# A change to a kernel

A Trainium2 kernel in raw Bass. Each change is traced through the code before it is run; then its result is given, and at the end why.

## The inputs

From the reference program:

~~~python
kernel_name = 'mk_adj_ffn_d1_adj_r2_e1c610'
_drawn_inputs = setup_inputs
def setup_inputs(seed: int=0):
    np.random.seed(seed)
    _w = jnp.asarray
    def _rec_inputs():
        import jax
        import jax.numpy as jnp
        _gk = jax.random.key(seed)
        x = -0.0002928 + 1 * jax.random.normal(jax.random.fold_in(_gk, 1), (3327, 256), jnp.float32)
        _a = jax.random.bernoulli(jax.random.fold_in(_gk, 2), 0.00480914, (3327, 3327))
        adj = _a
        return (x, adj)
    x, adj = _rec_inputs()
    def _L0_gnn_setup():
        import jax, jax.numpy as jnp
        import numpy as np
        N = 4096
        D = 256
        NEG = -1e+30
        key = jax.random.key(seed)
        ks = jax.random.split(key, 5)
        neuron_states = jax.random.normal(ks[0], (N, D), dtype=jnp.float32)
        adjacency = jax.random.bernoulli(ks[1], 0.05, (N, N))
        Wq = jax.random.normal(ks[2], (D, D), dtype=jnp.float32) / np.sqrt(D)
        Wk = jax.random.normal(ks[3], (D, D), dtype=jnp.float32) / np.sqrt(D)
        Wv = jax.random.normal(ks[4], (D, D), dtype=jnp.float32) / np.sqrt(D)
        return {'neuron_states': neuron_states, 'adjacency': adjacency, 'Wq': Wq, 'Wk': Wk, 'Wv': Wv}
    _L0_gnn_all = _L0_gnn_setup()
    _L0_gnn_in = {k: v for k, v in _L0_gnn_all.items() if k in ('Wq', 'Wk', 'Wv')}
    del _L0_gnn_all
    def _L0_ffn_setup():
        import jax, jax.numpy as jnp
        import numpy as np
        E = 64
        K = 2
        CAP = 256
        H = 256
        FFN = 1024
        B, S = (8, 2048)
        key = jax.random.key(seed)
        ks = jax.random.split(key, 6)
        hidden_states = jax.random.normal(ks[0], (B, S, H), dtype=jnp.float32)
        router_w = jax.random.normal(ks[1], (E, H), dtype=jnp.float32) * (0.01 / np.sqrt(H))
        w1 = jax.random.normal(ks[2], (FFN, H), dtype=jnp.float32) * (1.0 / np.sqrt(H))
        b1 = jnp.zeros((FFN,), dtype=jnp.float32)
        w2 = jax.random.normal(ks[3], (H, FFN), dtype=jnp.float32) * (1.0 / np.sqrt(FFN))
        b2 = jnp.zeros((H,), dtype=jnp.float32)
        return {'hidden_states': hidden_states, 'router_w': router_w, 'w1': w1, 'b1': b1, 'w2': w2, 'b2': b2}
    _L0_ffn_all = _L0_ffn_setup()
    _L0_ffn_in = {k: v for k, v in _L0_ffn_all.items() if k in ('router_w', 'w1', 'b1', 'w2', 'b2')}
    del _L0_ffn_all
    return {'x': x, 'adj': adj, 'L0_gnn_Wq': _L0_gnn_in['Wq'], 'L0_gnn_Wk': _L0_gnn_in['Wk'], 'L0_gnn_Wv': _L0_gnn_in['Wv'], 'L0_ffn_router_w': _L0_ffn_in['router_w'], 'L0_ffn_w1': _L0_ffn_in['w1'], 'L0_ffn_b1': _L0_ffn_in['b1'], 'L0_ffn_w2': _L0_ffn_in['w2'], 'L0_ffn_b2': _L0_ffn_in['b2']}
def setup_inputs(seed=0):
    import zlib
    import numpy as np
    out = dict(_drawn_inputs(seed))
    spreads = {'L0_ffn_b1': (0.0, 0.8), 'L0_ffn_b2': (0.0, 2.0)}
    factors = {'L0_ffn_router_w': 26.008, 'L0_ffn_w1': 4.132, 'L0_ffn_w2': 3.698}
    for name, (base, spread) in spreads.items():
        noise = np.random.default_rng([zlib.crc32(name.encode()), seed]).standard_normal(out[name].shape)
        drawn = base * np.exp(spread * noise) if base else spread * noise
        out[name] = jnp.asarray(drawn.astype(out[name].dtype))
    for name, factor in factors.items():
        out[name] = (out[name] * factor).astype(out[name].dtype)
    return out
~~~

## The kernel

This version passes the check below. Parts that the changes do not touch are left out, as marked.

~~~python
from contextlib import ExitStack
import concourse.bass as bass
from concourse import mybir
ACT = mybir.ActivationFunctionType
ALU = mybir.AluOpType
AX = mybir.AxisListType
F32 = mybir.dt.float32
F32R = mybir.dt.float32r
BF16 = mybir.dt.bfloat16
U8 = mybir.dt.uint8
P = 128
EPS = 1e-5
CAPACITY = 256
NO_EDGE = -1e30
BIG = 3e38
def ds(start, size):
    return bass.ds(start, size)
def at_least(engine, semaphore, value):
    if not isinstance(value, int) or value > 0:
        engine.wait_ge(semaphore, value)
def build(nc, x, edges, Wq, Wk, WvT, router_wT, w1T_in, b1, w2T_in, b2, out):
    N, D = x.shape
    E = router_wT.shape[1]
    F = w1T_in.shape[1]
    TILES = N // P
    BLOCKS = TILES // 2
    KEYS = TILES * P
    KC = D // P
    B = 2 * P
    CHUNK = 512
    CH = (KEYS + CHUNK - 1) // CHUNK
    FT = F // P
    FP = FT // 2
    VW = D + 2
    HEAD = 2 * CHUNK
    assert TILES == 2 * BLOCKS and BLOCKS > 3 and D == 256 and F % B == 0
    def width(g):
        return min(CHUNK, KEYS - g * CHUNK)
    with ExitStack() as ctx:
        def sb(name, shape, dt):
            return ctx.enter_context(nc.sbuf_tensor(name, shape, dt))
        def sem(name):
            return ctx.enter_context(nc.semaphore(name))
        GROUPS = [(0, 4), (4, 10), (10, 18), (18, TILES)]
        tokens = sb("tokens", [P, TILES * D], F32)
        xnT_hi = sb("xnT_hi", [P, KC, KEYS], F32R)
        xnT_lo = sb("xnT_lo", [P, KC, KEYS], F32R)
        v_hi = sb("v_hi", [P, TILES * VW], F32R)
        v_lo = sb("v_lo", [P, TILES * VW], F32R)
# ... lines 50 to 54 left out
        qT_hi = sb("qT_hi", [P, KC, B], F32R)
        qT_lo = sb("qT_lo", [P, KC, B], F32R)
        a_hi = sb("a_hi", [P, KC, D], F32R)
        a_lo = sb("a_lo", [P, KC, D], F32R)
        xhat = sb("xhat", [P, 2, D], F32)
# ... lines 60 to 63 left out
        ident = sb("ident", [P, P], F32)
        before = sb("before", [P, P], BF16)
# ... lines 66 to 68 left out
        stats = sb("stats", [P, TILES * 6], F32)
        mean1 = sb("mean1", [P, TILES], F32)
        rstd1 = sb("rstd1", [P, TILES], F32)
        mean2 = sb("mean2", [P, TILES], F32)
        rstd2 = sb("rstd2", [P, TILES], F32)
        gates = sb("gates", [P, TILES], F32)
        tmp1 = sb("tmp1", [P, TILES], F32)
        tmp2 = sb("tmp2", [P, TILES], F32)
        chunk_max = sb("chunk_max", [P, 2, CH], F32)
        row_max = sb("row_max", [P, 2], F32)
        minus_max = sb("minus_max", [P, 2], F32)
        has_edge = sb("has_edge", [P, 2], F32)
# ... lines 81 to 100 left out
        wvT_hi = probsT_hi[:, 0, :].rearrange("p (k d) -> p k d", k=KC)
        wvT_lo = probsT_lo[:, 0, :].rearrange("p (k d) -> p k d", k=KC)
# ... lines 103 to 112 left out
        def bank(name):
            return ctx.enter_context(nc.psum_tensor(name, [P, CHUNK], F32))
        score_ps = [bank(f"score_ps{i}") for i in range(2)]
        turn_ps = [bank(f"turn_ps{i}") for i in range(2)]
# ... lines 117 to 119 left out
        qT_ps = q_ps[:].rearrange("p (k b) -> p k b", k=KC)
# ... lines 121 to 128 left out
        x_in = [sem(f"x_in{i}") for i in range(len(GROUPS))]
        edges_in = sem("edges_in")
        consts_made = sem("consts_made")
        zeroed = sem("zeroed")
        v_columns_made = sem("v_columns_made")
        a_ready = sem("a_ready")
        a_hi_out = sem("a_hi_out")
        a_split = sem("a_split")
        stats_made = sem("stats_made")
        ln_seq = sem("ln_seq")
        var1_ready = sem("var1_ready")
        rstd1_ready = sem("rstd1_ready")
        xn_ready = sem("xn_ready")
        xn_turned = sem("xn_turned")
        stage_hi = sem("stage_hi")
        stage_split = sem("stage_split")
        stage_kept = sem("stage_kept")
        xn_kept = sem("xn_kept")
        v_ready = sem("v_ready")
        v_hi_out = sem("v_hi_out")
        v_split = sem("v_split")
# ... lines 150 to 194 left out
        waited_apart = sem("waited_apart")
        FINISH_STEPS, ROUTE_STEPS, GATE_STEPS = 5, 9, 3
        block = ctx.enter_context(nc.Block())
        def wait_apart(engine, semaphore, value):
            at_least(engine, semaphore, value)
            engine.sem_inc(waited_apart, 1)
        def tile_of(m):
            return ds(m * D, D)
        @block.sync
        def _(sp):
            for (first_tile, end), landed in zip(GROUPS, x_in):
                sp.dma_start(tokens[:, first_tile * D:end * D].rearrange("p (t d) -> p t d", d=D),
                             x[first_tile * P:end * P].rearrange("(t p) d -> p t d", p=P)).then_inc(landed, 16)
            def load_edges(n):
                wait_apart(sp, mask_ready, n)
                sp.dma_start(edges_sb[:], edges[ds(n * P, P)]).then_inc(edges_in, 16)
            load_edges(0)
            with sp.Fori(1, TILES) as n:
# ... lines 213 to 224 left out
        def _(pool):
            g = nc.gpsimd
            g.memset(ident[:], 0.0).then_inc(zeroed, 1)
            g.memset(before[:], 0.0).then_inc(zeroed, 1)
            g.memset(ones[:], 1.0).then_inc(consts_made, 1)
            g.memset(minus_half[:], -0.5).then_inc(consts_made, 1)
            pool.wait_ge(zeroed, 2)
            g.affine_select(out=ident[:], in_=ident[:], compare_op=ALU.not_equal, fill=1.0, base=0,
                            pattern=[[-1, P]], channel_multiplier=1).then_inc(consts_made, 1)
            g.affine_select(out=before[:], in_=before[:], compare_op=ALU.is_ge, fill=1.0, base=0,
                            pattern=[[-1, P]], channel_multiplier=1).then_inc(consts_made, 1)
            g.iota(rev[:], pattern=[[-1, E]], base=E, channel_multiplier=0,
                   allow_small_or_imprecise_dtypes=True).then_inc(consts_made, 1)
            pool.wait_ge(consts_made, 5)
            def power(i):
                cols = slice(*GROUPS[i])
                pool.wait_ge(var1_ready, i + 1)
                g.tensor_tensor(rstd1[:, cols], rstd1[:, cols], minus_half[:, cols], ALU.pow) \
                    .then_inc(rstd1_ready, 1)
            power(0)
            for i, (first_tile, end) in enumerate(GROUPS):
                if i + 1 < len(GROUPS):
                    power(i + 1)
                with pool.Fori(first_tile // 2, end // 2) as b:
                    for t in range(2):
                        m = 2 * b + t
                        pool.wait_ge(stage_split, m + 1)
                        g.tensor_copy(xnT_lo[:, :, ds(m * P, P)], qT_lo[:, :, t * P:(t + 1) * P]) \
                            .then_inc(stage_kept, 1)
            with pool.Fori(0, TILES) as m:
                pool.wait_ge(var2_ready, m + 1)
                g.tensor_tensor(rstd2[:, ds(m, 1)], var_eps[:], minus_half[:, 0:1], ALU.pow) \
                    .then_inc(rstd2_ready, 1)
        @block.tensor
        def _(pe):
            def split_product(out_ps, lhs, rhs, start, stop):
                pe.matmul(out_ps, lhs[0], rhs[0], start=start, stop=False)
                pe.matmul(out_ps, lhs[0], rhs[1], start=False, stop=False)
                return pe.matmul(out_ps, lhs[1], rhs[0], start=False, stop=stop)
            pe.wait_ge(weights_in, 16 * 4)
            pe.wait_ge(consts_made, 5)
            for m in range(KC):
                for k in range(KC):
                    mm = pe.matmul(qT_ps[:, m], wnat[:, 0, k, m * P:(m + 1) * P], wnat[:, 1, k],
                                   start=(k == 0), stop=(k == KC - 1))
            mm.then_inc(a_ready, 1)
            def prep_turn(m, t):
                pe.wait_ge(xn_ready, m + 1)
                at_least(pe, xn_kept, m - 1)
                for k in range(KC):
                    mm = pe.transpose(turn_ps[t][:, k * P:(k + 1) * P], xhat[:, t, k * P:(k + 1) * P], ident[:])
                mm.then_inc(xn_turned, 1)
            def prep_v(m, t):
                pe.wait_ge(stage_split, m + 1)
                at_least(pe, v_split, m - 1)
                for k in range(KC):
                    cols = slice(t * P, (t + 1) * P)
                    mm = split_product(score_ps[t][:, 0:D], (qT_hi[:, k, cols], qT_lo[:, k, cols]),
                                       (wvT_hi[:, k], wvT_lo[:, k]), k == 0, k == KC - 1)
                mm.then_inc(v_ready, 1)
            prep_turn(0, 0)
            pe.wait_ge(a_split, 2)
            prep_turn(1, 1)
            prep_v(0, 0)
            with pe.Fori(1, BLOCKS) as b:
                prep_turn(2 * b, 0)
                prep_v(2 * b - 1, 1)
                prep_turn(2 * b + 1, 1)
                prep_v(2 * b, 0)
            prep_v(TILES - 1, 1)
            def queries(b):
                at_least(pe, q_split, 2 * b)
                for m in range(KC):
                    for k in range(KC):
                        cols = ds(b * B, B)
                        mm = split_product(qT_ps[:, m], (a_hi[:, k, m * P:(m + 1) * P], a_lo[:, k, m * P:(m + 1) * P]),
                                           (xnT_hi[:, k, cols], xnT_lo[:, k, cols]), k == 0, k == KC - 1)
                mm.then_inc(q_ready, 1)
            def scores(n, t, g):
                if g == 0:
# ... lines 305 to 313 left out
            def turn_probs(m, t, g):
                if g in (0, HEAD // CHUNK):
                    pe.wait_ge(exp_done, 2 * m + 1 + (g > 0))
                at_least(pe, probs_split, CH * m + g - 1)
                ps = turn_ps[(CH * t + g) % 2]
                for j in range(width(g) // P):
                    at = g * CHUNK + j * P
                    mm = pe.transpose(ps[:, j * P:(j + 1) * P], probs[:, t, at:at + P], ident[:])
                mm.then_inc(probs_turned, 1)
            def values(m, t, g):
                pe.wait_ge(probs_split, CH * m + g + 1)
                if g == 0:
                    at_least(pe, attn_taken, m - 1)
                s = (CH * t + g) % 2
                last = width(g) // P - 1
                for j in range(last + 1):
                    key_tile = g * (CHUNK // P) + j
                    hi, lo = probsT_hi[:, s, j * P:(j + 1) * P], probsT_lo[:, s, j * P:(j + 1) * P]
                    v = v_hi[:, key_tile * VW:(key_tile + 1) * VW]
                    end = g == CH - 1 and j == last
                    pe.matmul(attn_ps[t][:, 0:VW], hi, v, start=(key_tile == 0), stop=False)
                    pe.matmul(attn_ps[t][:, 0:D], hi, v_lo[:, key_tile * VW:key_tile * VW + D], start=False, stop=False)
                    mm = pe.matmul(attn_ps[t][:, 0:VW], lo, v, start=False, stop=end)
                mm.then_inc(values_done, 1)
            def turn_xhat(m, t):
                pe.wait_ge(xhat_ready, m + 1)
                at_least(pe, gates_ready, m)
                for k in range(KC):
                    mm = pe.transpose(rT_ps[:, k], xhat[:, t, k * P:(k + 1) * P], ident[:])
                mm.then_inc(xhat_turned, 1)
            def logits(m):
                pe.wait_ge(router_split, m + 1)
                for k in range(KC):
                    mm = split_product(logits_ps, (rT_hi[:, k], rT_lo[:, k]), (rwT_hi[:, k], rwT_lo[:, k]),
                                       k == 0, k == KC - 1)
                mm.then_inc(logits_ready, 1)
            def ranks(m):
                pe.wait_ge(picks_ready, m + 1)
                pe.matmul(rank_ps, before[:], picked[:], start=True, stop=True)
                pe.matmul(total_ps, ones[:], picked[:], start=True, stop=True).then_inc(ranks_ready, 1)
            def step(n, t, next_block=None, new=True, old=True, post=True, late=True):
                m, u = n - 1, 1 - t
                for g in range(CH + 2):
                    if new and g < CH:
                        scores(n, t, g)
                    if next_block is not None and g == 2:
                        queries(next_block)
                    if old and 1 <= g <= CH:
                        turn_probs(m, u, g - 1)
                    if late and g == 1:
                        ranks(n - 3)
                    if post and g == 3:
                        turn_xhat(n - 2, t)
                    if post and g == 5:
                        logits(n - 2)
                    if old and g >= 2:
                        values(m, u, g - 2)
            pe.wait_ge(a_split, 3)
            pe.wait_ge(xn_kept, TILES)
            pe.wait_ge(stage_kept, TILES)
            queries(0)
            pe.wait_ge(v_split, TILES)
            pe.wait_ge(v_columns_made, 2)
            step(0, 0, old=False, post=False, late=False)
# ... lines 378 to 430 left out
        def _(act):
# ... lines 432 to 438 left out
            act.dma_start(b2_sb[:], b2.rearrange("(o d) -> o d", o=1).broadcast_to([P, D])).then_inc(biases_in, 16)
            def copy(dst, src):
                return a.activation(dst, src, ACT.Copy)
            def make_mask(n, t):
                act.wait_ge(edges_in, 16 * n + 16)
                at_least(act, scores_taken, CH * (n - 1))
                a.activation(no_edge[:, t], edges_sb[:], ACT.Copy, bias=NO_EDGE, scale=-NO_EDGE) \
                    .then_inc(mask_ready, 1)
            act.wait_ge(weights_in, 16 * 4)
            copy(wvT_hi, wnat[:, 2]).then_inc(a_hi_out, 1)
            copy(rwT_hi[:], rwnat).then_inc(a_hi_out, 1)
            act.wait_ge(a_ready, 1)
            copy(a_hi[:], qT_ps).then_inc(a_hi_out, 1)
            def prep_stage(m, t):
                act.wait_ge(xn_turned, m + 1)
                at_least(act, v_ready, m - 1)
                at_least(act, stage_kept, m - 1)
                turned = turn_ps[t][:, 0:KC * P].rearrange("p (k t) -> p k t", k=KC)
                copy(qT_hi[:, :, t * P:(t + 1) * P], turned).then_inc(stage_hi, 1)
                act.wait_ge(stage_split, m + 1)
                copy(xnT_hi[:, :, ds(m * P, P)], turned).then_inc(xn_kept, 1)
            def prep_v(m, t):
                act.wait_ge(v_ready, m + 1)
                copy(v_hi[:, ds(m * VW, D)], score_ps[t][:, 0:D]).then_inc(v_hi_out, 1)
            prep_stage(0, 0)
            prep_stage(1, 1)
            prep_v(0, 0)
            with act.Fori(1, BLOCKS) as b:
                prep_stage(2 * b, 0)
                prep_v(2 * b - 1, 1)
                prep_stage(2 * b + 1, 1)
                prep_v(2 * b, 0)
            prep_v(TILES - 1, 1)
            make_mask(0, 0)
            make_mask(1, 1)
            def queries_hi(n, h, b):
                act.wait_ge(q_ready, b + 1)
                at_least(act, q_split, n)
                at_least(act, scores_ready, CH * (n - 1))
                copy(qT_hi[:, :, h * P:(h + 1) * P], qT_ps[:, :, h * P:(h + 1) * P]).then_inc(q_hi_out, 1)
            def exps(m, t):
                act.wait_ge(minus_max_ready, m + 1)
                for part in (probs[:, t, 0:HEAD], probs[:, t, HEAD:KEYS]):
                    a.activation(part, part, ACT.Exp, bias=minus_max[:, t:t + 1]).then_inc(exp_done, 1)
            def probs_hi(m, t, g):
                act.wait_ge(probs_turned, CH * m + g + 1)
                at_least(act, values_done, CH * m + g - 1)
                s = (CH * t + g) % 2
                copy(probsT_hi[:, s, 0:width(g)], turn_ps[s][:, 0:width(g)]).then_inc(probs_hi_out, 1)
            def router_hi(m):
                act.wait_ge(xhat_turned, m + 1)
                at_least(act, logits_ready, m)
                copy(rT_hi[:], rT_ps).then_inc(router_hi_out, 1)
            def router_exps(m):
                act.wait_ge(best_ready, m + 1)
                at_least(act, gates_ready, m)
                a.activation(router_exp[:], logits_sb[:], ACT.Exp, bias=best[:, 1:2],
                             accum_out=router_sum[:]).then_inc(router_exp_done, 1)
            def step(n, t, next_block=None, old=True, post=True, mask=True):
                if old:
                    exps(n - 1, 1 - t)
                for g in range(CH):
                    if old:
                        probs_hi(n - 1, 1 - t, g)
                    if g == 2 and post:
                        router_hi(n - 2)
                    if g == 2 and next_block is not None:
                        queries_hi(n + 1, 1 - t, next_block)
                    if g == 0 and mask:
                        make_mask(n + 1, 1 - t)
                    if g == 5 and post:
                        router_exps(n - 2)
            act.wait_ge(v_ready, TILES)
            act.wait_ge(stage_kept, TILES)
            queries_hi(0, 0, 0)
            queries_hi(1, 1, 0)
            step(1, 1, next_block=1, post=False)
# ... lines 516 to 521 left out
            act.wait_ge(scores_ready, CH * TILES)
            copy(w1T[0], w1nat).then_inc(w_hi_out, 1)
            step(TILES, 0, mask=False)
            act.wait_ge(w2_in, 16)
            copy(w2T[0], w2nat).then_inc(w_hi_out, 1)
            def fx_hi(b):
                act.wait_ge(fx_turned, b + 1)
# ... lines 529 to 558 left out
        def _(dve):
            v = nc.vector
            def lo(dst, src, hi):
                return v.tensor_tensor(dst, src, hi, ALU.subtract)
            ones_col = v_hi[:].rearrange("p (t w) -> p t w", t=TILES)[:, :, D:D + 1]
            zero_col = v_hi[:].rearrange("p (t w) -> p t w", t=TILES)[:, :, D + 1:D + 2]
            v.memset(ones_col.bitcast(F32), 1.0).then_inc(v_columns_made, 1)
            v.memset(zero_col.bitcast(F32), 0.0).then_inc(v_columns_made, 1)
            v.memset(queue[:], 0.0).then_inc(gate_seq, 1)
            st = stats[:].rearrange("p (t s) -> p t s", t=TILES)
            def first_norm(i):
                first_tile, end = GROUPS[i]
                dve.wait_ge(x_in[i], 16)
                with dve.Fori(first_tile, end) as m:
                    v.bn_stats(stats[:, ds(m * 6, 6)], tokens[:, tile_of(m)]).then_inc(stats_made, 1)
                dve.wait_ge(stats_made, end)
                c = slice(first_tile, end)
                even_mean, even_var, odd_mean, odd_var = st[:, c, 1], st[:, c, 2], st[:, c, 4], st[:, c, 5]
                v.tensor_tensor(mean1[:, c], even_mean, odd_mean, ALU.add).then_inc(ln_seq, 1)
                v.tensor_tensor(tmp1[:, c], even_mean, odd_mean, ALU.subtract).then_inc(ln_seq, 1)
                v.tensor_tensor(tmp2[:, c], even_var, odd_var, ALU.add).then_inc(ln_seq, 1)
                dve.wait_ge(ln_seq, 6 * i + 3)
                v.tensor_scalar(mean1[:, c], mean1[:, c], 0.5, None, ALU.mult).then_inc(ln_seq, 1)
                v.scalar_tensor_tensor(out=tmp1[:, c], in0=tmp1[:, c], scalar=0.25, in1=tmp1[:, c], op0=ALU.mult,
                                       op1=ALU.mult).then_inc(ln_seq, 1)
                v.tensor_scalar(tmp2[:, c], tmp2[:, c], 1.0 / D, EPS, ALU.mult, ALU.add).then_inc(ln_seq, 1)
                dve.wait_ge(ln_seq, 6 * i + 6)
                v.tensor_tensor(rstd1[:, c], tmp1[:, c], tmp2[:, c], ALU.add).then_inc(var1_ready, 1)
            def normalise(dst, m, mean, rstd):
                return v.tensor_scalar(dst, tokens[:, tile_of(m)], mean[:, ds(m, 1)], rstd[:, ds(m, 1)],
                                       ALU.subtract, ALU.mult)
            def prep_xn(m, t):
                at_least(dve, xn_turned, m - 1)
                normalise(xhat[:, t], m, mean1, rstd1).then_inc(xn_ready, 1)
            def prep_stage(m, t):
                dve.wait_ge(stage_hi, m + 1)
                cols = slice(t * P, (t + 1) * P)
                lo(qT_lo[:, :, cols], turn_ps[t][:, 0:KC * P].rearrange("p (k t) -> p k t", k=KC),
                   qT_hi[:, :, cols]).then_inc(stage_split, 1)
            def prep_v(m, t):
                dve.wait_ge(v_hi_out, m + 1)
                lo(v_lo[:, ds(m * VW, D)], score_ps[t][:, 0:D], v_hi[:, ds(m * VW, D)]).then_inc(v_split, 1)
            first_norm(0)
            dve.wait_ge(a_hi_out, 2)
            lo(wvT_lo, wnat[:, 2], wvT_hi).then_inc(a_split, 1)
            lo(rwT_lo[:], rwnat, rwT_hi[:]).then_inc(a_split, 1)
            dve.wait_ge(rstd1_ready, 1)
            prep_xn(0, 0)
            prep_xn(1, 1)
            dve.wait_ge(a_hi_out, 3)
            lo(a_lo[:], qT_ps, a_hi[:]).then_inc(a_split, 1)
            def prep(m, t, more=True, before_v=True):
                prep_stage(m, t)
                if more:
                    prep_xn(m + 2, t)
                if before_v:
                    prep_v(m - 1, 1 - t)
            prep(0, 0, before_v=False)
            prep(1, 1)
            for i, (first_tile, end) in enumerate(GROUPS):
                if i + 1 < len(GROUPS):
                    first_norm(i + 1)
                if i > 0:
                    with dve.Fori(first_tile // 2, end // 2 - 1) as b:
                        prep(2 * b, 0)
                        prep(2 * b + 1, 1)
                if i + 1 < len(GROUPS):
                    dve.wait_ge(rstd1_ready, i + 2)
                    prep(end - 2, 0)
                    prep(end - 1, 1)
            prep(TILES - 2, 0, more=False)
            prep(TILES - 1, 1, more=False)
            prep_v(TILES - 1, 1)
            def queries_lo(n, h):
                dve.wait_ge(q_hi_out, n + 1)
                cols = slice(h * P, (h + 1) * P)
                lo(qT_lo[:, :, cols], qT_ps[:, :, cols], qT_hi[:, :, cols]).then_inc(q_split, 1)
            def take_scores(n, t, g):
                if g == 0:
                    at_least(dve, probs_turned, CH * (n - 1))
                    dve.wait_ge(mask_ready, n + 1)
                wait_apart(dve, scores_ready, CH * n + g + 1)
                w = width(g)
                keys = slice(g * CHUNK, g * CHUNK + w)
                v.tensor_tensor_reduce(probs[:, t, keys], score_ps[(CH * t + g) % 2][:, 0:w], no_edge[:, t, keys],
                                       1.0, -BIG, ALU.add, ALU.max, chunk_max[:, t, g:g + 1]) \
                    .then_inc(scores_taken, 1)
            def maximum(n, t):
                dve.wait_ge(scores_taken, CH * (n + 1))
                v.tensor_reduce(row_max[:, t:t + 1], chunk_max[:, t], AX.X, ALU.max).then_inc(max_seq, 1)
                dve.wait_ge(max_seq, n + 1)
                v.tensor_scalar(minus_max[:, t:t + 1], row_max[:, t:t + 1], -1.0, None, ALU.mult) \
                    .then_inc(minus_max_ready, 1)
                v.tensor_scalar(has_edge[:, t:t + 1], row_max[:, t:t + 1], NO_EDGE / 2, None, ALU.is_gt)
            def probs_lo(m, t, g):
                dve.wait_ge(probs_hi_out, CH * m + g + 1)
                s = (CH * t + g) % 2
                w = width(g)
                lo(probsT_lo[:, s, 0:w], turn_ps[s][:, 0:w], probsT_hi[:, s, 0:w]).then_inc(probs_split, 1)
            def finish(m, t):
                seq = FINISH_STEPS * m
                def link(ins, k):
                    ins.then_inc(finish_seq, 1)
                    dve.wait_ge(finish_seq, seq + k)
                dve.wait_ge(values_done, CH * (m + 1))
                link(v.reciprocal(inv_sum[:, t:t + 1], attn_ps[t][:, D:D + 1]), 1)
                link(v.tensor_tensor(row_scale[:, t:t + 1], inv_sum[:, t:t + 1], has_edge[:, t:t + 1], ALU.mult), 2)
                v.scalar_tensor_tensor(out=tokens[:, tile_of(m)], in0=attn_ps[t][:, 0:D], scalar=row_scale[:, t:t + 1],
                                       in1=tokens[:, tile_of(m)], op0=ALU.mult, op1=ALU.add).then_inc(attn_taken, 1)
                wait_apart(dve, attn_taken, m + 1)
                link(v.bn_stats(stats2[:], tokens[:, tile_of(m)]), 3)
                dve.sem_inc(waited_apart, 1)
                link(v.bn_aggr(meanvar2[:], stats2[:]), 4)
                at_least(dve, rstd2_ready, m)
                v.tensor_scalar(var_eps[:], meanvar2[:, 1:2], EPS, None, ALU.add).then_inc(var2_ready, 1)
                link(v.tensor_copy(mean2[:, ds(m, 1)], meanvar2[:, 0:1]), 5)
            def second_norm(m, t):
                dve.wait_ge(rstd2_ready, m + 1)
                dve.wait_ge(finish_seq, FINISH_STEPS * (m + 1))
                at_least(dve, xhat_turned, m - 1)
                normalise(xhat[:, t], m, mean2, rstd2).then_inc(xhat_ready, 1)
            def router_lo(m):
                dve.wait_ge(router_hi_out, m + 1)
                lo(rT_lo[:], rT_ps, rT_hi[:]).then_inc(router_split, 1)
            def route_link(m, ins, k):
                ins.then_inc(route_seq, 1)
                dve.wait_ge(route_seq, ROUTE_STEPS * m + k)
            def pick_first(m):
                dve.wait_ge(logits_ready, m + 1)
                at_least(dve, router_exp_done, m)
                route_link(m, v.tensor_copy(logits_sb[:], logits_ps), 1)
                route_link(m, v.tensor_reduce(best[:, 0:1], logits_sb[:], AX.X, ALU.max), 2)
                v.tensor_scalar(best[:, 1:2], best[:, 0:1], -1.0, None, ALU.mult).then_inc(best_ready, 1)
                route_link(m, v.scalar_tensor_tensor(out=cand[:], in0=logits_sb[:], scalar=best[:, 0:1], in1=rev[:],
                                                     op0=ALU.is_equal, op1=ALU.mult), 3)
                route_link(m, v.tensor_reduce(best[:, 2:3], cand[:], AX.X, ALU.max), 4)
            def pick_second(m):
                route_link(m, v.tensor_scalar(first[:], rev[:], best[:, 2:3], None, ALU.is_equal), 5)
                route_link(m, v.scalar_tensor_tensor(out=rest[:], in0=first[:], scalar=-BIG, in1=logits_sb[:],
                                                     op0=ALU.mult, op1=ALU.add), 6)
                route_link(m, v.tensor_reduce(best[:, 3:4], rest[:], AX.X, ALU.max), 7)
            def pick_both(m):
                route_link(m, v.scalar_tensor_tensor(out=cand[:], in0=rest[:], scalar=best[:, 3:4], in1=rev[:],
                                                     op0=ALU.is_equal, op1=ALU.mult), 8)
                route_link(m, v.tensor_reduce(best[:, 4:5], cand[:], AX.X, ALU.max), 9)
                at_least(dve, ranks_ready, m)
                v.scalar_tensor_tensor(out=picked[:], in0=rev[:], scalar=best[:, 4:5], in1=first[:],
                                       op0=ALU.is_equal, op1=ALU.add).then_inc(picks_ready, 1)
            def gate(m):
                seq = 1 + GATE_STEPS * m
                dve.wait_ge(ranks_ready, m + 1)
                dve.wait_ge(router_exp_done, m + 1)
                v.tensor_tensor(rank[:], rank_ps, queue[:], ALU.add).then_inc(gate_seq, 1)
                v.reciprocal(best[:, 5:6], router_sum[:])
                dve.wait_ge(gate_seq, seq + 1)
                v.tensor_tensor(queue[:], total_ps, queue[:], ALU.add)
                v.scalar_tensor_tensor(out=kept[:], in0=rank[:], scalar=float(CAPACITY), in1=picked[:],
                                       op0=ALU.is_lt, op1=ALU.mult).then_inc(gate_seq, 1)
                dve.wait_ge(gate_seq, seq + 2)
                v.tensor_tensor_reduce(cand[:], kept[:], router_exp[:], 1.0, 0.0, ALU.mult, ALU.add,
                                       best[:, 6:7]).then_inc(gate_seq, 1)
                dve.wait_ge(gate_seq, seq + 3)
                v.tensor_tensor(gates[:, ds(m, 1)], best[:, 6:7], best[:, 5:6], ALU.mult).then_inc(gates_ready, 1)
            def step(n, t, next_block=None, new=True, old=True, post=True, late=True):
                m, u = n - 1, 1 - t
                for g in range(CH + 1):
                    if new and g < CH:
                        take_scores(n, t, g)
                    if post and g == 0:
                        finish(n - 2, t)
                    if old and 1 <= g:
                        probs_lo(m, u, g - 1)
                    if late and g == 1:
                        gate(n - 3)
                    if post and g == 2:
                        second_norm(n - 2, t)
                    if post and g == 3:
                        router_lo(n - 2)
                    if g == 4 and next_block is not None:
                        queries_lo(n + 1, u)
                    if new and g == CH - 1:
                        maximum(n, t)
                    if post and g == CH - 1:
                        pick_first(n - 2)
                    if post and g == CH:
                        pick_second(n - 2)
                        pick_both(n - 2)
            queries_lo(0, 0)
            queries_lo(1, 1)
            step(0, 0, old=False, post=False, late=False)
# ... lines 749 to 754 left out
            dve.wait_ge(w_hi_out, 1)
            lo(w1T[1], w1nat, w1T[0]).then_inc(w_split, 1)
            step(TILES, 0, new=False)
            dve.wait_ge(w_hi_out, 2)
            lo(w2T[1], w2nat, w2T[0]).then_inc(w_split, 1)
            def fx_norm(b):
                at_least(dve, fx_turned, b)
                normalise(fx[:, 0], 2 * b, mean2, rstd2)
                normalise(fx[:, 1], 2 * b + 1, mean2, rstd2).then_inc(fx_ready, 1)
# ... lines 764 to 788 left out
            second_norm(TILES - 1, 1)
            router_lo(TILES - 1)
            fx_norm(1)
            pick_first(TILES - 1)
            pick_second(TILES - 1)
            pick_both(TILES - 1)
            gate(TILES - 1)
            dve.wait_ge(gates_ready, TILES)
            dve.wait_ge(biases_in, 16 * 2)
# ... lines 798 to 801 left out
def kernel(**inputs):
# ... lines 803 to 822 left out
    for name, array in laid_out.items():
        a = _np.ascontiguousarray(array)
        arrays[f"in_{name}"] = a
        args.append(nc.dram_tensor(f"in_{name}", a.shape, _mybir.dt.from_np(a.dtype), kind="ExternalInput").ap())
    args.append(nc.dram_tensor("out", (n + pad, d), _mybir.dt.float32, kind="ExternalOutput").ap())
# ... lines 828 to 831 left out
~~~

## The check

Each version is built for the chip and then run in the instruction-level simulator with its race detector on. The run must end, and the outputs must be finite and agree with the reference within bounds. A version can fail by a data race, a semaphore race, a deadlock, NaN or inf, wrong values, a read of memory that it has not written, or a refusal by the build. The simulator fills memory that was never written with NaN and refuses most reads of bytes that still belong to an earlier tile.

## Change 1, to the kernel above

~~~diff
--- before.py
+++ after.py
@@ -41,7 +41,7 @@
             return ctx.enter_context(nc.sbuf_tensor(name, shape, dt))
         def sem(name):
             return ctx.enter_context(nc.semaphore(name))
-        GROUPS = [(0, 4), (4, 10), (10, 18), (18, TILES)]
+        GROUPS = [(0, 2), (2, 6), (6, 12), (12, 19), (19, TILES)]
         tokens = sb("tokens", [P, TILES * D], F32)
         xnT_hi = sb("xnT_hi", [P, KC, KEYS], F32R)
         xnT_lo = sb("xnT_lo", [P, KC, KEYS], F32R)
@@ -74,6 +74,7 @@
         gates = sb("gates", [P, TILES], F32)
         tmp1 = sb("tmp1", [P, TILES], F32)
         tmp2 = sb("tmp2", [P, TILES], F32)
+        shift1 = sb("shift1", [P, TILES], F32)
         chunk_max = sb("chunk_max", [P, 2, CH], F32)
         row_max = sb("row_max", [P, 2], F32)
         minus_max = sb("minus_max", [P, 2], F32)
@@ -140,10 +141,9 @@
         rstd1_ready = sem("rstd1_ready")
         xn_ready = sem("xn_ready")
         xn_turned = sem("xn_turned")
-        stage_hi = sem("stage_hi")
-        stage_split = sem("stage_split")
-        stage_kept = sem("stage_kept")
-        xn_kept = sem("xn_kept")
+        xn_hi_out = sem("xn_hi_out")
+        xn_split = sem("xn_split")
+        shift1_ready = sem("shift1_ready")
         v_ready = sem("v_ready")
         v_hi_out = sem("v_hi_out")
         v_split = sem("v_split")
@@ -195,6 +195,8 @@
         waited_apart = sem("waited_apart")
         FINISH_STEPS, ROUTE_STEPS, GATE_STEPS = 5, 9, 3
         block = ctx.enter_context(nc.Block())
+        def group_of(m):
+            return next(i for i, (first_tile, end) in enumerate(GROUPS) if m < end)
         def wait_apart(engine, semaphore, value):
             at_least(engine, semaphore, value)
             engine.sem_inc(waited_apart, 1)
@@ -241,16 +243,8 @@
                 pool.wait_ge(var1_ready, i + 1)
                 g.tensor_tensor(rstd1[:, cols], rstd1[:, cols], minus_half[:, cols], ALU.pow) \
                     .then_inc(rstd1_ready, 1)
-            power(0)
-            for i, (first_tile, end) in enumerate(GROUPS):
-                if i + 1 < len(GROUPS):
-                    power(i + 1)
-                with pool.Fori(first_tile // 2, end // 2) as b:
-                    for t in range(2):
-                        m = 2 * b + t
-                        pool.wait_ge(stage_split, m + 1)
-                        g.tensor_copy(xnT_lo[:, :, ds(m * P, P)], qT_lo[:, :, t * P:(t + 1) * P]) \
-                            .then_inc(stage_kept, 1)
+            for i in range(len(GROUPS)):
+                power(i)
             with pool.Fori(0, TILES) as m:
                 pool.wait_ge(var2_ready, m + 1)
                 g.tensor_tensor(rstd2[:, ds(m, 1)], var_eps[:], minus_half[:, 0:1], ALU.pow) \
@@ -261,37 +255,33 @@
                 pe.matmul(out_ps, lhs[0], rhs[0], start=start, stop=False)
                 pe.matmul(out_ps, lhs[0], rhs[1], start=False, stop=False)
                 return pe.matmul(out_ps, lhs[1], rhs[0], start=False, stop=stop)
+            pe.wait_ge(consts_made, 5)
+            def prep_turn(m):
+                pe.wait_ge(xn_ready, m + 1)
+                at_least(pe, xn_split, m - 1)
+                for k in range(KC):
+                    mm = pe.transpose(turn_ps[m % 2][:, k * P:(k + 1) * P], xhat[:, m % 2, k * P:(k + 1) * P], ident[:])
+                mm.then_inc(xn_turned, 1)
+            def prep_v(m):
+                pe.wait_ge(xn_split, m + 1)
+                at_least(pe, v_split, m - 1)
+                for k in range(KC):
+                    tile = slice(m * P, (m + 1) * P)
+                    mm = split_product(score_ps[m % 2][:, 0:D], (xnT_hi[:, k, tile], xnT_lo[:, k, tile]),
+                                       (wvT_hi[:, k], wvT_lo[:, k]), k == 0, k == KC - 1)
+                mm.then_inc(v_ready, 1)
+            prep_turn(0)
             pe.wait_ge(weights_in, 16 * 4)
-            pe.wait_ge(consts_made, 5)
             for m in range(KC):
                 for k in range(KC):
                     mm = pe.matmul(qT_ps[:, m], wnat[:, 0, k, m * P:(m + 1) * P], wnat[:, 1, k],
                                    start=(k == 0), stop=(k == KC - 1))
             mm.then_inc(a_ready, 1)
-            def prep_turn(m, t):
-                pe.wait_ge(xn_ready, m + 1)
-                at_least(pe, xn_kept, m - 1)
-                for k in range(KC):
-                    mm = pe.transpose(turn_ps[t][:, k * P:(k + 1) * P], xhat[:, t, k * P:(k + 1) * P], ident[:])
-                mm.then_inc(xn_turned, 1)
-            def prep_v(m, t):
-                pe.wait_ge(stage_split, m + 1)
-                at_least(pe, v_split, m - 1)
-                for k in range(KC):
-                    cols = slice(t * P, (t + 1) * P)
-                    mm = split_product(score_ps[t][:, 0:D], (qT_hi[:, k, cols], qT_lo[:, k, cols]),
-                                       (wvT_hi[:, k], wvT_lo[:, k]), k == 0, k == KC - 1)
-                mm.then_inc(v_ready, 1)
-            prep_turn(0, 0)
             pe.wait_ge(a_split, 2)
-            prep_turn(1, 1)
-            prep_v(0, 0)
-            with pe.Fori(1, BLOCKS) as b:
-                prep_turn(2 * b, 0)
-                prep_v(2 * b - 1, 1)
-                prep_turn(2 * b + 1, 1)
-                prep_v(2 * b, 0)
-            prep_v(TILES - 1, 1)
+            for m in range(1, TILES):
+                prep_turn(m)
+                prep_v(m - 1)
+            prep_v(TILES - 1)
             def queries(b):
                 at_least(pe, q_split, 2 * b)
                 for m in range(KC):
@@ -362,15 +352,13 @@
                         turn_probs(m, u, g - 1)
                     if late and g == 1:
                         ranks(n - 3)
-                    if post and g == 3:
+                    if post and g == 4:
                         turn_xhat(n - 2, t)
-                    if post and g == 5:
+                    if post and g == 6:
                         logits(n - 2)
                     if old and g >= 2:
                         values(m, u, g - 2)
             pe.wait_ge(a_split, 3)
-            pe.wait_ge(xn_kept, TILES)
-            pe.wait_ge(stage_kept, TILES)
             queries(0)
             pe.wait_ge(v_split, TILES)
             pe.wait_ge(v_columns_made, 2)
@@ -447,28 +435,31 @@
             act.wait_ge(weights_in, 16 * 4)
             copy(wvT_hi, wnat[:, 2]).then_inc(a_hi_out, 1)
             copy(rwT_hi[:], rwnat).then_inc(a_hi_out, 1)
-            act.wait_ge(a_ready, 1)
-            copy(a_hi[:], qT_ps).then_inc(a_hi_out, 1)
-            def prep_stage(m, t):
+            def prep_norm(m):
+                i = group_of(m)
+                act.wait_ge(shift1_ready, i + 1)
+                at_least(act, xn_turned, m - 1)
+                a.activation(xhat[:, m % 2], tokens[:, m * D:(m + 1) * D], ACT.Identity,
+                             bias=shift1[:, m:m + 1], scale=rstd1[:, m:m + 1]).then_inc(xn_ready, 1)
+            def prep_hi(m):
                 act.wait_ge(xn_turned, m + 1)
-                at_least(act, v_ready, m - 1)
-                at_least(act, stage_kept, m - 1)
-                turned = turn_ps[t][:, 0:KC * P].rearrange("p (k t) -> p k t", k=KC)
-                copy(qT_hi[:, :, t * P:(t + 1) * P], turned).then_inc(stage_hi, 1)
-                act.wait_ge(stage_split, m + 1)
-                copy(xnT_hi[:, :, ds(m * P, P)], turned).then_inc(xn_kept, 1)
-            def prep_v(m, t):
+                copy(xnT_hi[:, :, m * P:(m + 1) * P],
+                     turn_ps[m % 2][:, 0:KC * P].rearrange("p (k t) -> p k t", k=KC)).then_inc(xn_hi_out, 1)
+            def prep_v(m):
                 act.wait_ge(v_ready, m + 1)
-                copy(v_hi[:, ds(m * VW, D)], score_ps[t][:, 0:D]).then_inc(v_hi_out, 1)
-            prep_stage(0, 0)
-            prep_stage(1, 1)
-            prep_v(0, 0)
-            with act.Fori(1, BLOCKS) as b:
-                prep_stage(2 * b, 0)
-                prep_v(2 * b - 1, 1)
-                prep_stage(2 * b + 1, 1)
-                prep_v(2 * b, 0)
-            prep_v(TILES - 1, 1)
+                copy(v_hi[:, m * VW:m * VW + D], score_ps[m % 2][:, 0:D]).then_inc(v_hi_out, 1)
+            prep_norm(0)
+            prep_norm(1)
+            for m in range(TILES):
+                prep_hi(m)
+                if m == 0:
+                    act.wait_ge(a_ready, 1)
+                    copy(a_hi[:], qT_ps).then_inc(a_hi_out, 1)
+                if m + 2 < TILES:
+                    prep_norm(m + 2)
+                if m > 0:
+                    prep_v(m - 1)
+            prep_v(TILES - 1)
             make_mask(0, 0)
             make_mask(1, 1)
             def queries_hi(n, h, b):
@@ -500,16 +491,14 @@
                 for g in range(CH):
                     if old:
                         probs_hi(n - 1, 1 - t, g)
-                    if g == 2 and post:
+                    if g == 3 and post:
                         router_hi(n - 2)
                     if g == 2 and next_block is not None:
                         queries_hi(n + 1, 1 - t, next_block)
                     if g == 0 and mask:
                         make_mask(n + 1, 1 - t)
-                    if g == 5 and post:
+                    if g == CH - 1 and post:
                         router_exps(n - 2)
-            act.wait_ge(v_ready, TILES)
-            act.wait_ge(stage_kept, TILES)
             queries_hi(0, 0, 0)
             queries_hi(1, 1, 0)
             step(1, 1, next_block=1, post=False)
@@ -566,69 +555,68 @@
             v.memset(zero_col.bitcast(F32), 0.0).then_inc(v_columns_made, 1)
             v.memset(queue[:], 0.0).then_inc(gate_seq, 1)
             st = stats[:].rearrange("p (t s) -> p t s", t=TILES)
-            def first_norm(i):
+            def statistics(m):
+                if m in [first_tile for first_tile, _ in GROUPS]:
+                    dve.wait_ge(x_in[group_of(m)], 16)
+                v.bn_stats(st[:, m], tokens[:, m * D:(m + 1) * D]).then_inc(stats_made, 1)
+            def group_variance(i):
                 first_tile, end = GROUPS[i]
-                dve.wait_ge(x_in[i], 16)
-                with dve.Fori(first_tile, end) as m:
-                    v.bn_stats(stats[:, ds(m * 6, 6)], tokens[:, tile_of(m)]).then_inc(stats_made, 1)
                 dve.wait_ge(stats_made, end)
                 c = slice(first_tile, end)
                 even_mean, even_var, odd_mean, odd_var = st[:, c, 1], st[:, c, 2], st[:, c, 4], st[:, c, 5]
                 v.tensor_tensor(mean1[:, c], even_mean, odd_mean, ALU.add).then_inc(ln_seq, 1)
                 v.tensor_tensor(tmp1[:, c], even_mean, odd_mean, ALU.subtract).then_inc(ln_seq, 1)
                 v.tensor_tensor(tmp2[:, c], even_var, odd_var, ALU.add).then_inc(ln_seq, 1)
-                dve.wait_ge(ln_seq, 6 * i + 3)
-                v.tensor_scalar(mean1[:, c], mean1[:, c], 0.5, None, ALU.mult).then_inc(ln_seq, 1)
+                dve.wait_ge(ln_seq, 5 * i + 3)
                 v.scalar_tensor_tensor(out=tmp1[:, c], in0=tmp1[:, c], scalar=0.25, in1=tmp1[:, c], op0=ALU.mult,
                                        op1=ALU.mult).then_inc(ln_seq, 1)
                 v.tensor_scalar(tmp2[:, c], tmp2[:, c], 1.0 / D, EPS, ALU.mult, ALU.add).then_inc(ln_seq, 1)
-                dve.wait_ge(ln_seq, 6 * i + 6)
+                dve.wait_ge(ln_seq, 5 * i + 5)
                 v.tensor_tensor(rstd1[:, c], tmp1[:, c], tmp2[:, c], ALU.add).then_inc(var1_ready, 1)
+            def group_shift(i):
+                c = slice(*GROUPS[i])
+                dve.wait_ge(rstd1_ready, i + 1)
+                v.scalar_tensor_tensor(out=shift1[:, c], in0=mean1[:, c], scalar=-0.5, in1=rstd1[:, c], op0=ALU.mult,
+                                       op1=ALU.mult).then_inc(shift1_ready, 1)
             def normalise(dst, m, mean, rstd):
                 return v.tensor_scalar(dst, tokens[:, tile_of(m)], mean[:, ds(m, 1)], rstd[:, ds(m, 1)],
                                        ALU.subtract, ALU.mult)
-            def prep_xn(m, t):
-                at_least(dve, xn_turned, m - 1)
-                normalise(xhat[:, t], m, mean1, rstd1).then_inc(xn_ready, 1)
-            def prep_stage(m, t):
-                dve.wait_ge(stage_hi, m + 1)
-                cols = slice(t * P, (t + 1) * P)
-                lo(qT_lo[:, :, cols], turn_ps[t][:, 0:KC * P].rearrange("p (k t) -> p k t", k=KC),
-                   qT_hi[:, :, cols]).then_inc(stage_split, 1)
-            def prep_v(m, t):
+            def prep_lo(m):
+                dve.wait_ge(xn_hi_out, m + 1)
+                tile = slice(m * P, (m + 1) * P)
+                lo(xnT_lo[:, :, tile], turn_ps[m % 2][:, 0:KC * P].rearrange("p (k t) -> p k t", k=KC),
+                   xnT_hi[:, :, tile]).then_inc(xn_split, 1)
+            def prep_v(m):
                 dve.wait_ge(v_hi_out, m + 1)
-                lo(v_lo[:, ds(m * VW, D)], score_ps[t][:, 0:D], v_hi[:, ds(m * VW, D)]).then_inc(v_split, 1)
-            first_norm(0)
+                cols = slice(m * VW, m * VW + D)
+                lo(v_lo[:, cols], score_ps[m % 2][:, 0:D], v_hi[:, cols]).then_inc(v_split, 1)
+            def statistics_ahead(m):
+                statistics(m)
+                if m + 1 == GROUPS[group_of(m)][1]:
+                    group_variance(group_of(m))
+            AHEAD = 7
+            for m in range(2):
+                statistics_ahead(m)
             dve.wait_ge(a_hi_out, 2)
             lo(wvT_lo, wnat[:, 2], wvT_hi).then_inc(a_split, 1)
             lo(rwT_lo[:], rwnat, rwT_hi[:]).then_inc(a_split, 1)
-            dve.wait_ge(rstd1_ready, 1)
-            prep_xn(0, 0)
-            prep_xn(1, 1)
-            dve.wait_ge(a_hi_out, 3)
-            lo(a_lo[:], qT_ps, a_hi[:]).then_inc(a_split, 1)
-            def prep(m, t, more=True, before_v=True):
-                prep_stage(m, t)
-                if more:
-                    prep_xn(m + 2, t)
-                if before_v:
-                    prep_v(m - 1, 1 - t)
-            prep(0, 0, before_v=False)
-            prep(1, 1)
-            for i, (first_tile, end) in enumerate(GROUPS):
-                if i + 1 < len(GROUPS):
-                    first_norm(i + 1)
-                if i > 0:
-                    with dve.Fori(first_tile // 2, end // 2 - 1) as b:
-                        prep(2 * b, 0)
-                        prep(2 * b + 1, 1)
-                if i + 1 < len(GROUPS):
-                    dve.wait_ge(rstd1_ready, i + 2)
-                    prep(end - 2, 0)
-                    prep(end - 1, 1)
-            prep(TILES - 2, 0, more=False)
-            prep(TILES - 1, 1, more=False)
-            prep_v(TILES - 1, 1)
+            group_shift(0)
+            for m in range(2, AHEAD):
+                statistics_ahead(m)
+                if m == 5:
+                    group_shift(1)
+            for m in range(TILES):
+                if m > 0 and m + 3 in [first_tile for first_tile, _ in GROUPS[2:]]:
+                    group_shift(group_of(m + 3))
+                prep_lo(m)
+                if m == 1:
+                    dve.wait_ge(a_hi_out, 3)
+                    lo(a_lo[:], qT_ps, a_hi[:]).then_inc(a_split, 1)
+                if m + AHEAD < TILES:
+                    statistics_ahead(m + AHEAD)
+                if m > 0:
+                    prep_v(m - 1)
+            prep_v(TILES - 1)
             def queries_lo(n, h):
                 dve.wait_ge(q_hi_out, n + 1)
                 cols = slice(h * P, (h + 1) * P)
@@ -683,7 +671,7 @@
             def route_link(m, ins, k):
                 ins.then_inc(route_seq, 1)
                 dve.wait_ge(route_seq, ROUTE_STEPS * m + k)
-            def pick_first(m):
+            def pick(m):
                 dve.wait_ge(logits_ready, m + 1)
                 at_least(dve, router_exp_done, m)
                 route_link(m, v.tensor_copy(logits_sb[:], logits_ps), 1)
@@ -692,12 +680,10 @@
                 route_link(m, v.scalar_tensor_tensor(out=cand[:], in0=logits_sb[:], scalar=best[:, 0:1], in1=rev[:],
                                                      op0=ALU.is_equal, op1=ALU.mult), 3)
                 route_link(m, v.tensor_reduce(best[:, 2:3], cand[:], AX.X, ALU.max), 4)
-            def pick_second(m):
                 route_link(m, v.tensor_scalar(first[:], rev[:], best[:, 2:3], None, ALU.is_equal), 5)
                 route_link(m, v.scalar_tensor_tensor(out=rest[:], in0=first[:], scalar=-BIG, in1=logits_sb[:],
                                                      op0=ALU.mult, op1=ALU.add), 6)
                 route_link(m, v.tensor_reduce(best[:, 3:4], rest[:], AX.X, ALU.max), 7)
-            def pick_both(m):
                 route_link(m, v.scalar_tensor_tensor(out=cand[:], in0=rest[:], scalar=best[:, 3:4], in1=rev[:],
                                                      op0=ALU.is_equal, op1=ALU.mult), 8)
                 route_link(m, v.tensor_reduce(best[:, 4:5], cand[:], AX.X, ALU.max), 9)
@@ -724,25 +710,22 @@
                 for g in range(CH + 1):
                     if new and g < CH:
                         take_scores(n, t, g)
-                    if post and g == 0:
-                        finish(n - 2, t)
                     if old and 1 <= g:
                         probs_lo(m, u, g - 1)
-                    if late and g == 1:
-                        gate(n - 3)
-                    if post and g == 2:
-                        second_norm(n - 2, t)
-                    if post and g == 3:
-                        router_lo(n - 2)
-                    if g == 4 and next_block is not None:
-                        queries_lo(n + 1, u)
                     if new and g == CH - 1:
                         maximum(n, t)
-                    if post and g == CH - 1:
-                        pick_first(n - 2)
+                    if post and g == 1:
+                        finish(n - 2, t)
+                    if late and g == 2:
+                        gate(n - 3)
+                    if post and g == 3:
+                        second_norm(n - 2, t)
+                    if post and g == 4:
+                        router_lo(n - 2)
+                    if g == 5 and next_block is not None:
+                        queries_lo(n + 1, u)
                     if post and g == CH:
-                        pick_second(n - 2)
-                        pick_both(n - 2)
+                        pick(n - 2)
             queries_lo(0, 0)
             queries_lo(1, 1)
             step(0, 0, old=False, post=False, late=False)
@@ -789,9 +772,7 @@
             second_norm(TILES - 1, 1)
             router_lo(TILES - 1)
             fx_norm(1)
-            pick_first(TILES - 1)
-            pick_second(TILES - 1)
-            pick_both(TILES - 1)
+            pick(TILES - 1)
             gate(TILES - 1)
             dve.wait_ge(gates_ready, TILES)
             dve.wait_ge(biases_in, 16 * 2)
~~~

### Trace

1. The hunks in order.
 - `GROUPS` becomes (0,2), (2,6), (6,12), (12,19), (19,TILES); `x_in` and the token DMAs follow it.
 - New SBUF tensor `shift1`, [P, TILES] F32.
 - The `stage_*` and `xn_kept` semaphores go; `xn_hi_out`, `xn_split` and `shift1_ready` come. `group_of` is new.
 - Pool: the `xnT_lo` copy loop goes; only `power(i)` for five groups remains before the `rstd2` loop.
 - PE: `prep_turn` and `prep_v` are unrolled, use `turn_ps[m % 2]` and `score_ps[m % 2]`, and read `xnT_hi`/`xnT_lo` directly. `turn_xhat` and `logits` move to g 4 and 6. Two waits before `queries(0)` go.
 - ACT: `prep_norm` writes `xhat` with Identity, bias `shift1`, scale `rstd1`; `prep_hi` writes `xnT_hi`. `router_hi` and `router_exps` move.
 - DVE: `statistics`, `group_variance`, `group_shift`, `prep_lo`, and a run-ahead schedule with `AHEAD = 7`; the picks merge and the step order changes.

2. Sizes. N is 3327 padded to a multiple of 128 with an even tile count: 3328 rows, so TILES = 26, BLOCKS = 13, CH = 7 (six chunks of 512, one of 256). `assert TILES == 2 * BLOCKS` holds. The groups end at 2, 6, 12, 19, 26. `shift1` adds 104 bytes per partition, too little growth to sum.

3. Who writes `shift1`, `rstd1` and `mean1` before ACT reads them? `group_variance` issues `mean1`, `tmp1`, `tmp2` (three `ln_seq` counts), waits `5 * i + 3`, issues two more, waits `5 * i + 5`, then increments `var1_ready`. The constants match: five counts per group. Pool's `power(i)` waits `var1_ready, i + 1` and increments `rstd1_ready`. `group_shift(i)` waits `rstd1_ready, i + 1`, computes (mean1 · -0.5) · rstd1 from the unhalved sum of means, and increments `shift1_ready`. ACT waits `shift1_ready, i + 1`, which carries the Pool write along. The Trainium skill's ScalarE page gives `func(scale * in + bias)`, so the value is (x − mean)·rstd. Each value used is written first, provided the chain for each group is started.

4. Does the start of the chain work on DVE? `for m in range(2)` runs `statistics_ahead(0)` and `(1)`; at m = 1, m + 1 = 2 equals the end of group 0, so `group_variance(0)` runs and `var1_ready` reaches 1. DVE then waits `a_hi_out, 2`, which ACT's first two copies supply before any `prep_norm`. `group_shift(0)` waits `rstd1_ready` 1, which `power(0)` supplies.
 Next, `range(2, 7)` does statistics 2 to 6. At m = 5, 5 + 1 = 6 is the end of group 1, so `group_variance(1)` runs, then `group_shift(1)` with `rstd1_ready` 2. Statistics 6 waits `x_in[2]`. This part runs.

5. First trips of the main loop, the other engines included. PE does `prep_turn(0)`, the `a` product into `qT_ps`, `a_split` 2, then `prep_turn(1)`, `prep_v(0)`. ACT does `prep_norm(0)`, `prep_norm(1)`, `prep_hi(0)`, waits `a_ready` 1, copies `a_hi`, and `prep_norm(2)` (needs `shift1_ready` 2, given).
 DVE m = 0: `prep_lo(0)`, statistics 7. DVE m = 1: `prep_lo(1)`, `a_lo` after `a_hi_out` 3, statistics 8, `prep_v(0)`. DVE m = 2: `prep_lo(2)`, statistics 9, `prep_v(1)`.
 Is `turn_ps` overwritten early? PE's `at_least(pe, xn_split, m - 1)` closes it: tile m − 2 has been read by ACT (its count precedes `prep_lo`) and by DVE. `score_ps` closes likewise on `v_split, m - 1`, and `xhat` on ACT's `xn_turned, m - 1`.

6. DVE at m = 3. The first line of the body is `if m > 0 and m + 3 in [first_tile for first_tile, _ in GROUPS[2:]]`. `GROUPS[2:]` has first tiles 6, 12, 19. 3 + 3 = 6, so `group_shift(group_of(6))` is called; 6 < 12 gives group 2. That issues `dve.wait_ge(rstd1_ready, 3)`.
 Has `group_variance(2)` been issued by then? It runs when `m + 1 == 12`, that is in `statistics_ahead(11)`. In the main loop `statistics_ahead(m + AHEAD)` reaches 11 at m = 4. Before the wait at m = 3, statistics ended at 2 + 7 = 9. So `var1_ready` stands at 2.

7. Could anything else raise `rstd1_ready` to 3? Its only printed increment is in Pool's `power(i)`; `power(2)` first does `pool.wait_ge(var1_ready, 3)`, and `var1_ready` is incremented only at the end of `group_variance`. The third one lies later in DVE's own stream, behind the blocked wait. DVE waits for Pool, Pool waits for DVE: a cycle inside the program order, independent of data or timing.

8. The others stop with them. ACT gets to m = 4, `prep_hi(4)`, then `prep_norm(6)` waits `shift1_ready` 3, which `group_shift(2)` would give. PE does `prep_turn(4)` (`xn_split` 3 is reached by DVE m = 2), then `prep_v(3)` waits `xn_split` 4, which needs `prep_lo(3)`, after the blocked call. No engine has another way forward.

9. The remaining groups. Group 3 ends at 19: statistics 18 comes at m = 11 while `group_shift(3)` is due at m = 9, the same inversion. Group 4 ends at 26: statistics 25 comes at m = 18, `group_shift(4)` at m = 16, inverted again.

10. Could something fail sooner? The added Identity activation takes [P, 1] bias and scale operands from SBUF, legal on ScalarE. `st[:, m]` is a six-column slice, the former operand's bytes. The removed waits before `queries(0)` lie after the stall; PE's `v_split, TILES` follows that product, while its last `prep_v` already waits `xn_split, TILES`. The moved router steps also lie after it. Nothing printed before DVE m = 3 is unordered.

11. Weighing. The cycle of steps 6 and 7 is certain on every schedule and comes in the preparation phase, before scores or routing. The forecast is a deadlock: DVE at `rstd1_ready` 3, Pool at `var1_ready` 3. The left-out lines do not bear on it.

Verdict before the run: it deadlocks (chance of passing: 2 in 100).

### Result

The version deadlocked.

~~~text
DeadlockException: Deadlock detected!
simulate(): machine quiescent with 20 timeline(s) still parked — deadlock:
  core 0 I-124: parked on SemWait { wait: SyncWait { sync_type: semaphore, id: 116, ant_name: Some("var1_ready"), wait_mode: sem_ge_imm, wait_value: Some(3), wait_reg: None }, receive_overhead_ns: 35 }
  core 0 I-194: parked on SemWait { wait: SyncWait { sync_type: semaphore, id: 121, ant_name: Some("xn_split"), wait_mode: sem_ge_imm, wait_value: Some(4), wait_reg: None }, receive_overhead_ns: 12 }
  core 0 I-2117: parked on SemWait { wait: SyncWait { sync_type: semaphore, id: 122, ant_name: Some("shift1_ready"), wait_mode: sem_ge_imm, wait_value: Some(3), wait_reg: None }, receive_overhead_ns: 4 }
  core 0 I-2723: parked on SemWait { wait: SyncWait { sync_type: semaphore, id: 117, ant_name: Some("rstd1_ready"), wait_mode: sem_ge_imm, wait_value: Some(3), wait_reg: None }, receive_overhead_ns: 7 }
[cut]
~~~

## Trying a fix

Steps 6, 7 and 9 of the trace found this fault. The message shows Pool at `var1_ready` 3, PE at `xn_split` 4, ACT at `shift1_ready` 3 and DVE at `rstd1_ready` 3. `AHEAD = 10` puts each variance before its shift, the inverted groups 3 and 4 included.

~~~diff
--- before.py
+++ after.py
@@ -595,5 +595,5 @@
                 if m + 1 == GROUPS[group_of(m)][1]:
                     group_variance(group_of(m))
-            AHEAD = 7
+            AHEAD = 10
             for m in range(2):
                 statistics_ahead(m)
~~~

With 10 tiles of lead, statistics 11, 18 and 25 are issued at m = 1, 8 and 15, while their shifts come at m = 3, 9 and 16. Pool can therefore answer every wait. The longer lead adds waits on `x_in` alone, which the DMAs satisfy unaided, and no buffer is reused by it. The remaining risk is a second fault in the reordered router steps or in left-out lines; the printed waits there close. Chance of passing: 88 in 100.

The patched version passed the check.

The run confirms that no wait stays unmet and the outputs agree; the patched version was not run on a chip. The patch cures the fault; 9 would leave group 3's shift ahead of its variance. The forecast's "waits on `x_in` alone" is false: `stats_made` and `ln_seq` waits move earlier too. DVE now meets `x_in[3]` at m = 2, not 5. With `AHEAD = 9`, calling `group_shift` between `statistics_ahead` and `prep_v` would also put every variance before its shift. With 7 that place is still too early, since group 2's shift would stay at m = 3 and its variance at m = 4.

## Why change 1 failed

The rule is that an engine's stream cannot pass its own unmet wait, so whatever in that stream the answer depends on must stand before the wait; the run's message bears it out. The base kernel kept this order by calling `first_norm(i + 1)` before waiting `rstd1_ready, i + 2`. A chip would hang too: the Trainium skill's page on hangs lists unsatisfiable semaphore waits as a cause.

The trace in hindsight. The forecast was right. Steps 6 and 7 decided it, and all four printed waits agree with steps 7 and 8. Step 2's padded row count rests on left-out lines of `kernel`, though 26 tiles follow from 3327 rows at 128 each. Step 9's inversions for groups 3 and 4 recount correctly but were never reached; the patched version has neither. Step 10's claim of order before the stall fits a run that ended in deadlock, not a race.

To carry over. When a change staggers producer and consumer calls in one engine's stream and the result returns through another engine, compute for every group the trip that issues the producer and the trip that waits, including their order within a trip.
